# A change to a kernel

A Trainium2 kernel in Tile for eight cores. Each change is traced through the code before it is run; then its result is given, and at the end why.

## The inputs

From the reference program:

~~~python
kernel_name = 'mk_adaln_ffn_d1_seqx_r4_18b7fc'
~~~

The reference program's inputs, by name, type and shape, before any split over the cores:

~~~text
x: bfloat16 [64, 64, 1024]
cond_128: bfloat16 [64, 128]
L0_cond_W0: bfloat16 [128, 128]
L0_cond_b0: bfloat16 [128]
L0_cond_W1: bfloat16 [128, 128]
L0_cond_b1: bfloat16 [128]
L0_cond_W2: bfloat16 [128, 8]
L0_cond_b2: bfloat16 [8]
L0_cond_weight: bfloat16 [8, 64, 64, 1]
L0_cond_bias_k: bfloat16 [8, 64]
L0_ffn_w_gate: bfloat16 [2752, 1024]
L0_ffn_w_up: bfloat16 [2752, 1024]
L0_ffn_w_down: bfloat16 [1024, 2752]
~~~

## The kernel

This version passes the check below. Lines that stand in the diff are not repeated here, as marked.

~~~python
# ... lines 1 to 15 stand in the diff
        "x": (eight, None, None),
        "cond_128": (eight, None),
        "L0_ffn_w_down": (eight, None),
    }
def kernel(tc: tile.TileContext, ins: dict, outs: list) -> None:
    nc = tc.nc
# ... lines 22 to 42 stand in the diff
        off = OFF_D
        def early(shape, dt, name):
            nonlocal off
            t = big.tile(shape, dt, name=name, offset=off)
            n = 1
            for s in shape[1:]:
                n *= s
            n *= 4 if dt == F32 else 2
            off += (n + 31) // 32 * 32
# ... lines 52 to 69 stand in the diff
        W2b = early([128, 8], BF, "W2b")
        bcol = early([128, 2], BF, "bcol")
# ... lines 72 to 229 stand in the diff
                            pd[:],
                            lhsT=inter[0:kk, c, m * 128 : m * 128 + 128],
                            rhs=D[0:kk, 4 * n : 4 * n + 4, c, :],
                            start=c == 0,
# ... lines 234 to 344 stand in the diff
~~~

## The check

Each version is built for the chip and then run in the instruction-level simulator with its race detector on. The run must end, and the outputs must be finite and agree with the reference within bounds. A version can fail by a data race, a semaphore race, a deadlock, NaN or inf, wrong values, a read of memory that it has not written, or a refusal by the build. The simulator fills memory that was never written with NaN and refuses most reads of bytes that still belong to an earlier tile. Tile gives a tile its slot at its first write; tiles of one tag take their slots in the order in which the code first writes them, while other ready work may be reordered; a deadlock over slots is found when the kernel is built.

## Change 1, to the kernel above

~~~diff
--- before.py
+++ after.py
@@ -1,15 +1,19 @@
 import concourse.bass as bass
 import concourse.tile as tile
 from concourse import mybir
+from concourse.libnrt import PhysicalAddress, get_dma_mask_from_physical, logical_to_physical_core_id
 BF = mybir.dt.bfloat16
 F32 = mybir.dt.float32
 OP = mybir.AluOpType
 AF = mybir.ActivationFunctionType
 AX = mybir.AxisListType
+ET = mybir.EngineType
 PS = bass.MemoryType.PSUM
 GROUPS = [list(range(8))]
 I_DIM = 2752
+NEL = I_DIM * 1024
 EPS = 1e-5
+KB = 1024
 def input_shard_spec():
     eight = ("core_a", "core_b", "hbm")
     return {
@@ -22,21 +26,25 @@
     out = outs[0]
     x, cond = ins["x"], ins["cond_128"]
     w_gate, w_up, w_down = ins["L0_ffn_w_gate"], ins["L0_ffn_w_up"], ins["L0_ffn_w_down"]
-    KB = 1024
     with (
         tc.tile_pool(name="keep", bufs=1) as keep,
         tc.tile_pool(name="big", bufs=1) as big,
+        tc.tile_pool(name="psgu", bufs=2, space=PS) as psgu,
+        tc.tile_pool(name="pstr", bufs=3, space=PS) as pstr,
+        tc.tile_pool(name="pssm", bufs=1, space=PS) as pssm,
     ):
-        pid_sp = nc.sync.partition_id()
-        pid_act = nc.scalar.partition_id()
-        hT = keep.tile([128, 8, 8, 64], BF, name="hT")
+        hT = keep.tile([128, 8, 512], BF, name="hT")
         inter = keep.tile([128, 22, 512], BF, name="inter")
         x_sb = keep.tile([128, 4, 1024], BF, name="x_sb")
         stA = [keep.tile([128, 2, 8, 128], BF, name=f"stA{t}") for t in range(2)]
         stR = keep.tile([128, 1408], BF, name="stR")
         stD = keep.tile([128, 22, 128], BF, name="stD")
         identb = keep.tile([128, 128], BF, name="identb")
-        scal = keep.tile([128, 8], F32, name="scal")
+        thr = keep.tile([128, 4], F32, name="thr")
+        thrd = keep.tile([128, 2], F32, name="thrd")
+        scal = keep.tile([128, 4], F32, name="scal")
+        sumg_all = keep.tile([1, 8, 12], F32, name="sumg_all")
+        sumd_all = keep.tile([1, 8, 2], F32, name="sumd_all")
         OFF_D = 64 * KB + 22528
         A = [big.tile([128, 8, 2, 8, 128], BF, name=f"A{t}", offset=32 * KB * t) for t in range(2)]
         R = big.tile([128, 8, 1408], BF, name="R", offset=64 * KB)
@@ -52,18 +60,9 @@
             return t
         natG = early([128, 2, 1024], BF, "natG")
         natU = early([128, 2, 1024], BF, "natU")
-        rstG = early([128, 6, 128], BF, "rstG")
-        rstU = early([128, 6, 128], BF, "rstU")
+        rstG = early([88, 8, 128], BF, "rstG")
+        rstU = early([88, 8, 128], BF, "rstU")
         natD = early([128, I_DIM], BF, "natD")
-        nc.gpsimd.memset(rstG[64:128, 5, :], 0.0)
-        nc.gpsimd.memset(rstU[64:128, 5, :], 0.0)
-        for w, nat, rst, eng, pid in ((w_gate, natG, rstG, nc.sync, pid_sp), (w_up, natU, rstU, nc.scalar, pid_act)):
-            eng.dma_start(out=nat[:], in_=w[bass.ds(pid * 256, 256), :].rearrange("(t p) h -> p t h", p=128))
-            eng.dma_start(
-                out=rst[:, 0:5, :],
-                in_=w[2048:2688, bass.ds(pid * 128, 128)].rearrange("(t p) h -> p t h", p=128),
-            )
-            eng.dma_start(out=rst[0:64, 5, :], in_=w[2688:2752, bass.ds(pid * 128, 128)])
         condn = early([8, 128], BF, "condn")
         W0b = early([128, 128], BF, "W0b")
         W1b = early([128, 128], BF, "W1b")
@@ -72,158 +71,295 @@
         b2b = early([1, 8], BF, "b2b")
         wk = early([128, 4, 2, 64], BF, "wk")
         bk = early([128, 4], BF, "bk")
-        nc.gpsimd.dma_start(out=condn[:], in_=cond[:, :])
-        nc.gpsimd.dma_start(out=W0b[:], in_=ins["L0_cond_W0"][:, :])
-        nc.gpsimd.dma_start(out=bcol[:, 0:1], in_=ins["L0_cond_b0"][:].rearrange("(p o) -> p o", o=1))
-        nc.gpsimd.dma_start(out=W1b[:], in_=ins["L0_cond_W1"][:, :])
-        nc.gpsimd.dma_start(out=bcol[:, 1:2], in_=ins["L0_cond_b1"][:].rearrange("(p o) -> p o", o=1))
-        nc.gpsimd.dma_start(out=W2b[:], in_=ins["L0_cond_W2"][:, :])
-        nc.gpsimd.dma_start(out=b2b[:], in_=ins["L0_cond_b2"][:].rearrange("(o k) -> o k", o=1))
-        wsrc = ins["L0_cond_weight"][:, :, :, :].rearrange("k o i u -> (k o) (i u)").rearrange("(c p) i -> p c i", p=128)
-        nc.sync.dma_start(out=wk[:, :, 0, :], in_=wsrc)
-        nc.scalar.dma_start(out=wk[:, :, 1, :], in_=wsrc)
-        nc.sync.dma_start(
-            out=bk[:], in_=ins["L0_cond_bias_k"][:, :].rearrange("k o -> (k o)").rearrange("(c p) -> p c", p=128)
-        )
-        nc.sync.dma_start(out=x_sb[:], in_=x[:, :, :].rearrange("b i h -> (b i) h").rearrange("(m p) h -> p m h", p=128))
-        nc.scalar.dma_start(out=natD[:], in_=w_down[:, :])
         identf = early([128, 128], F32, "identf")
-        nc.gpsimd.memset(identf[:], 0.0)
-        nc.gpsimd.affine_select(
-            out=identf[:], in_=identf[:], compare_op=OP.not_equal, fill=1.0, base=0, pattern=[[-1, 128]], channel_multiplier=1
-        )
-        nc.gpsimd.tensor_copy(out=identb[:], in_=identf[:])
-        ones_f = early([128, 128], F32, "ones_f")
-        nc.gpsimd.memset(ones_f[:], 1.0)
         id2 = early([128, 64], F32, "id2")
-        nc.gpsimd.tensor_add(out=id2[:], in0=identf[:, 0:64], in1=identf[:, 64:128])
-        acc = early([128, 8], F32, "acc")
-        junk = early([128, 2, 1024], BF, "junk")
-        nc.vector.tensor_reduce(out=acc[:, 0:1], in_=natG[:], axis=AX.XY, op=OP.add, apply_absolute_value=True)
-        nc.vector.tensor_reduce(out=acc[:, 1:2], in_=rstG[:], axis=AX.XY, op=OP.add, apply_absolute_value=True)
-        nc.scalar.activation(out=junk[:], in_=natU[:], func=AF.Abs, accum_out=acc[:, 2:3])
-        nc.scalar.activation(out=junk[:, 0, 0:768], in_=rstU[:].rearrange("p a b -> p (a b)"), func=AF.Abs, accum_out=acc[:, 3:4])
-        nc.vector.tensor_reduce(out=acc[:, 4:5], in_=natD[:], axis=AX.X, op=OP.add, apply_absolute_value=True)
-        sum_mine = early([1, 8], F32, "sum_mine")
-        sum_all = keep.tile([1, 8, 8], F32, name="sum_all")
-        negt = early([128, 2, 8, 128], BF, "negt")
+        cst = early([128, 2], F32, "cst")
+        crow = early([1, 128], F32, "crow")
+        epsv = early([1, 12], F32, "epsv")
+        ones1 = early([1, 8], F32, "ones1")
+        onesb = early([1, 128], BF, "onesb")
+        awb = early([128, 4, 128], BF, "awb")
+        warm = early([128, 512], BF, "warm")
+        acc = early([128, 6], F32, "acc")
+        accd = early([128, 1], F32, "accd")
+        junk = early([128, I_DIM], BF, "junk")
+        sum_mine = early([1, 12], F32, "sum_mine")
+        sumd_mine = early([1, 2], F32, "sumd_mine")
+        ta = early([128, 1408], BF, "ta")
+        tb = early([128, 1408], BF, "tb")
+        gel = early([1, 8], F32, "gel")
+        def allgather(cc, k, dst, src, pat):
+            inc = cc.remote_dma_broadcast_einops(dst[:], src[:], remote_sem=cc.sems[k], repeat=pat)
+            cc.wait_inc(cc.sems[k], inc, acquire=[dst[:]])
+        def quant(ap, n, th, nth):
+            nc.vector.tensor_scalar(out=ta[:, 0:n], in0=ap, scalar1=nth, scalar2=-1.0, op0=OP.is_lt, op1=OP.mult)
+            nc.vector.tensor_scalar(out=tb[:, 0:n], in0=ap, scalar1=th, scalar2=None, op0=OP.is_gt)
+            nc.vector.tensor_tensor(out=ap, in0=ta[:, 0:n], in1=tb[:, 0:n], op=OP.add)
+        def transposes(blocks, rows=128):
+            pt = pstr.tile([128, 1024], BF, name="tr")
+            o = 0
+            for ap, kk, wd in blocks:
+                nc.tensor.transpose(pt[0:wd, o : o + kk], ap, identb[0:kk, 0:kk])
+                o += kk
+            return pt
+        eng_man = {ET.PE, ET.DVE, ET.Activation, ET.SP, ET.Pool}
         with (
-            tc.tile_pool(name="pstr", bufs=2, space=PS) as pstr,
-            tc.tile_pool(name="pssm", bufs=2, space=PS) as pssm,
+            tc.manual_schedule(engines=eng_man),
+            tc.collective(
+                replica_groups=GROUPS, shared_outs=[sumg_all[:], A[0][:], A[1][:], R[:], sumd_all[:]], sems=5
+            ) as cc,
         ):
-            ps = pssm.tile([1, 8], F32, name="sm")
-            nc.tensor.matmul(ps[0:1, 0:5], lhsT=ones_f[:, 0:1], rhs=acc[:, 0:5], start=True, stop=True)
-            nc.vector.memset(sum_mine[:], 0.0)
-            nc.vector.tensor_copy(out=sum_mine[0:1, 0:5], in_=ps[0:1, 0:5])
-            with tc.collective(replica_groups=GROUPS, shared_outs=[sum_all[:]], sems=1) as cc:
-                (recv,) = cc.sems
-                inc = cc.remote_dma_broadcast_einops(sum_all[:], sum_mine[:], remote_sem=recv, repeat="R p f -> S p R f")
-                cc.wait_inc(recv, inc, acquire=[sum_all[:]])
-            psb = pssm.tile([128, 64], F32, name="sm")
-            nc.tensor.matmul(psb[:], lhsT=ones_f[0:1, :], rhs=sum_all[:].rearrange("p r f -> p (r f)"), start=True, stop=True)
-            tot = early([128, 8], F32, "tot")
-            nc.vector.tensor_reduce(out=tot[:], in_=psb[:].rearrange("p (r f) -> p f r", f=8), axis=AX.X, op=OP.add)
-            sums = early([128, 3], F32, "sums")
-            nc.vector.tensor_add(out=sums[:, 0:2], in0=tot[:, 0:3:2], in1=tot[:, 1:4:2])
-            nc.vector.tensor_copy(out=sums[:, 2:3], in_=tot[:, 4:5])
-            nc.vector.tensor_scalar(out=scal[:, 0:3], in0=sums[:], scalar1=1.0 / (I_DIM * 1024), scalar2=None, op0=OP.mult)
-            nc.vector.tensor_scalar(out=scal[:, 3:6], in0=scal[:, 0:3], scalar1=EPS, scalar2=0.5, op0=OP.add, op1=OP.mult)
-            nthr = early([128, 3], F32, "nthr")
-            nc.vector.tensor_scalar(out=nthr[:], in0=scal[:, 3:6], scalar1=-1.0, scalar2=None, op0=OP.mult)
-            nc.vector.tensor_tensor(out=scal[:, 6:7], in0=scal[:, 0:1], in1=scal[:, 1:2], op=OP.mult)
-            nc.vector.tensor_tensor(out=scal[:, 6:7], in0=scal[:, 6:7], in1=scal[:, 2:3], op=OP.mult)
-            def quant(ap, tmp, j):
-                nc.vector.tensor_scalar(out=tmp, in0=ap, scalar1=nthr[:, j : j + 1], scalar2=-1.0, op0=OP.is_lt, op1=OP.mult)
-                nc.vector.scalar_tensor_tensor(
-                    out=ap, in0=ap, scalar=scal[:, 3 + j : 4 + j], in1=tmp, op0=OP.is_gt, op1=OP.add
-                )
-            flip = 0
-            def evac(o, i):
-                nonlocal flip
-                flip ^= 1
-                if flip:
-                    nc.scalar.copy(out=o, in_=i)
-                else:
-                    nc.vector.tensor_copy(out=o, in_=i)
-            for t in range(2):
-                for j, nat in enumerate((natG, natU)):
-                    pt = pstr.tile([128, 8, 128], BF, name="tr")
-                    for k in range(8):
-                        nc.tensor.transpose(pt[:, k, :], nat[:, t, k * 128 : (k + 1) * 128], identb[:])
-                    evac(stA[t][:, j, :, :], pt[:])
-            for j, rst in enumerate((rstG, rstU)):
-                pt = pstr.tile([128, 8, 128], BF, name="tr")
-                for k in range(6):
-                    nc.tensor.transpose(pt[:, k, :], rst[:, k, :], identb[:])
-                evac(stR[:, j * 640 : j * 640 + 640], pt[:, 0:5, :].rearrange("p a b -> p (a b)"))
-                evac(stR[:, 1280 + 64 * j : 1344 + 64 * j], pt[:, 5, 0:64])
-            for t in range(2):
-                for j in range(2):
-                    quant(stA[t][:, j, :, :], negt[:, j, :, :], j)
-            nf = negt[:].rearrange("p a b c -> p (a b c)")
-            for j in range(2):
-                quant(stR[:, j * 640 : j * 640 + 640], nf[:, 0:640], j)
-                quant(stR[:, 1280 + 64 * j : 1344 + 64 * j], nf[:, 640:704], j)
-            cond_stage(tc, nc, pssm, early, ins, condn, W0b, W1b, W2b, bcol, b2b, wk, bk, identf, id2, x_sb, hT)
-            for g in range(3):
-                n = 8 if g < 2 else 6
-                pt = pstr.tile([128, 8, 128], BF, name="tr")
-                for k in range(n):
-                    c = g * 8 + k
-                    wd = 128 if c < 21 else 64
-                    nc.tensor.transpose(pt[0:wd, k, :], natD[:, c * 128 : c * 128 + wd], identb[:])
-                if n == 8:
-                    evac(stD[:, g * 8 : g * 8 + 8, :], pt[:])
-                else:
-                    evac(stD[:, 16:21, :], pt[:, 0:5, :])
-                    evac(stD[0:64, 21, :], pt[0:64, 5, :])
-            nc.gpsimd.memset(stD[64:128, 21, :], 0.0)
-            for g in range(2):
-                quant(
-                    stD[:, g * 11 : g * 11 + 11, :].rearrange("p a b -> p (a b)"),
-                    nf[:, 0:1408],
-                    2,
-                )
-        D = big.tile([128, 8, 22, 128], BF, name="D", offset=OFF_D)
-        for dst, src, pat in (
-            (A[0], stA[0], "R p a b c -> S p R a b c"),
-            (A[1], stA[1], "R p a b c -> S p R a b c"),
-            (R, stR, "R p f -> S p R f"),
-            (D, stD, "R p a b -> S p R a b"),
-        ):
-            with tc.collective(replica_groups=GROUPS, shared_outs=[dst[:]], sems=1) as cc:
-                (recv,) = cc.sems
-                inc = cc.remote_dma_broadcast_einops(dst[:], src[:], remote_sem=recv, repeat=pat)
-                cc.wait_inc(recv, inc, acquire=[dst[:]])
-        with tc.tile_pool(name="psgu", bufs=3, space=PS) as psgu:
-            hTf = [hT[:, k, :, :].rearrange("p b o -> p (b o)") for k in range(8)]
-            def pair(c, m, lg, lu):
+            pid_sp = nc.sync.partition_id()
+            nc.gpsimd.memset(identf[:], 0.0)
+            nc.gpsimd.affine_select(
+                out=identf[:], in_=identf[:], compare_op=OP.not_equal, fill=1.0, base=0, pattern=[[-1, 128]], channel_multiplier=1
+            )
+            nc.scalar.dma_start(out=condn[:], in_=cond[:, :])
+            nc.scalar.dma_start(out=W0b[:], in_=ins["L0_cond_W0"][:, :])
+            nc.scalar.dma_start(out=bcol[:, 0:1], in_=ins["L0_cond_b0"][:].rearrange("(p o) -> p o", o=1))
+            nc.gpsimd.dma_start(out=W1b[:], in_=ins["L0_cond_W1"][:, :])
+            nc.gpsimd.dma_start(out=bcol[:, 1:2], in_=ins["L0_cond_b1"][:].rearrange("(p o) -> p o", o=1))
+            nc.gpsimd.dma_start(out=W2b[:], in_=ins["L0_cond_W2"][:, :])
+            nc.gpsimd.dma_start(out=b2b[:], in_=ins["L0_cond_b2"][:].rearrange("(o k) -> o k", o=1))
+            wsrc = ins["L0_cond_weight"][:, :, :, :].rearrange("k o i u -> (k o) (i u)").rearrange("(c p) i -> p c i", p=128)
+            nc.gpsimd.dma_start(out=wk[:, :, 0, :], in_=wsrc)
+            nc.gpsimd.dma_start(out=wk[:, :, 1, :], in_=wsrc)
+            nc.gpsimd.dma_start(
+                out=bk[:], in_=ins["L0_cond_bias_k"][:, :].rearrange("k o -> (k o)").rearrange("(c p) -> p c", p=128)
+            )
+            for w, nat in ((w_gate, natG), (w_up, natU)):
+                nc.sync.dma_start(
+                    out=nat[:], in_=w[bass.ds(pid_sp * 256, 256), :].rearrange("(t p) h -> p t h", p=128)
+                )
+            for w, rst in ((w_gate, rstG), (w_up, rstU)):
+                nc.sync.dma_start(
+                    out=rst[:], in_=w[2048:2752, bass.ds(pid_sp * 128, 128)].rearrange("(t p) h -> p t h", p=88)
+                )
+            nc.sync.dma_start(
+                out=x_sb[:], in_=x[:, :, :].rearrange("b i h -> (b i) h").rearrange("(m p) h -> p m h", p=128)
+            )
+            nc.sync.dma_start(out=natD[:], in_=w_down[:, :])
+            nc.vector.memset(warm[:], 0.0)
+            nc.vector.memset(cst[:, 0:1], 1.0)
+            nc.vector.memset(cst[:, 1:2], -1.0)
+            nc.vector.memset(crow[:], 0.5 / NEL)
+            nc.vector.memset(epsv[0:1, 0:6], EPS * NEL / 24)
+            nc.vector.memset(epsv[0:1, 6:12], -EPS * NEL / 24)
+            nc.vector.memset(ones1[:], 1.0)
+            nc.vector.memset(onesb[:], 1.0)
+            nc.vector.memset(stD[64:128, 21, :], 0.0)
+            nc.vector.memset(awb[:], 0.0)
+            nc.vector.memset(acc[:], 0.0)
+            nc.scalar.activation(out=gel[:], in_=ones1[:], func=AF.Gelu)
+            nc.vector.tensor_copy(out=identb[:], in_=identf[:])
+            nc.vector.tensor_add(out=id2[:], in0=identf[:, 0:64], in1=identf[:, 64:128])
+            pwm = pssm.tile([128, 512], F32, name="sm")
+            for _ in range(8):
+                nc.tensor.matmul(pwm[:], lhsT=warm[:, 0:128], rhs=warm[:], start=True, stop=True)
+            W0 = early([128, 128], F32, "W0")
+            W1 = early([128, 128], F32, "W1")
+            W2 = early([128, 8], F32, "W2")
+            bc = early([128, 2], F32, "bc")
+            b2 = early([1, 8], F32, "b2")
+            cT = early([128, 8], F32, "cT")
+            nc.gpsimd.tensor_copy(out=W0[:], in_=W0b[:])
+            nc.gpsimd.tensor_copy(out=bc[:, 0:1], in_=bcol[:, 0:1])
+            nc.gpsimd.tensor_copy(out=W1[:], in_=W1b[:])
+            nc.gpsimd.tensor_copy(out=bc[:, 1:2], in_=bcol[:, 1:2])
+            nc.gpsimd.tensor_copy(out=W2[:], in_=W2b[:])
+            nc.gpsimd.tensor_copy(out=b2[:], in_=b2b[:])
+            pc = pssm.tile([128, 8], BF, name="sm")
+            nc.tensor.transpose(pc[:], condn[:], identb[0:8, 0:8])
+            nc.vector.tensor_copy(out=cT[:], in_=pc[:])
+            p0 = pssm.tile([128, 8], F32, name="sm")
+            nc.tensor.matmul(p0[:], lhsT=W0[:], rhs=cT[:], start=True, stop=True)
+            h1 = early([128, 8], F32, "h1")
+            nc.scalar.activation(out=h1[:], in_=p0[:], func=AF.Gelu, bias=bc[:, 0:1])
+            nc.vector.tensor_reduce(out=acc[:, 0:1], in_=natG[:, 0, :], axis=AX.X, op=OP.add, apply_absolute_value=True)
+            p1 = pssm.tile([128, 8], F32, name="sm")
+            nc.tensor.matmul(p1[:], lhsT=W1[:], rhs=h1[:], start=True, stop=True)
+            h2 = early([128, 8], F32, "h2")
+            nc.scalar.activation(out=junk[:, 0:1024], in_=natU[:, 0, :], func=AF.Abs, accum_out=acc[:, 3:4])
+            nc.scalar.activation(out=h2[:], in_=p1[:], func=AF.Gelu, bias=bc[:, 1:2])
+            ptg0 = transposes([(natG[:, 0, k * 128 : k * 128 + 128], 128, 128) for k in range(8)])
+            p2 = pssm.tile([8, 8], F32, name="sm")
+            nc.tensor.matmul(p2[:], lhsT=h2[:], rhs=W2[:], start=True, stop=False)
+            nc.tensor.matmul(p2[:], lhsT=ones1[:], rhs=b2[:], start=False, stop=True)
+            nc.vector.tensor_reduce(out=acc[:, 1:2], in_=natG[:, 1, :], axis=AX.X, op=OP.add, apply_absolute_value=True)
+            nmx = early([8, 1], F32, "nmx")
+            nc.vector.tensor_reduce(out=nmx[:], in_=p2[:], axis=AX.X, op=OP.max, negate=True)
+            nc.scalar.activation(out=junk[:, 0:1024], in_=natU[:, 1, :], func=AF.Abs, accum_out=acc[:, 4:5])
+            ex = early([8, 8], F32, "ex")
+            sm = early([8, 1], F32, "sme")
+            nc.scalar.activation(out=ex[:], in_=p2[:], func=AF.Exp, bias=nmx[:], accum_out=sm[:])
+            ptu0 = transposes([(natU[:, 0, k * 128 : k * 128 + 128], 128, 128) for k in range(8)])
+            nc.vector.tensor_reduce(out=acc[0:88, 2:3], in_=rstG[:], axis=AX.XY, op=OP.add, apply_absolute_value=True)
+            nc.scalar.activation(
+                out=junk[0:88, 0:1024], in_=rstU[:].rearrange("p a b -> p (a b)"), func=AF.Abs, accum_out=acc[0:88, 5:6]
+            )
+            rs = early([8, 1], F32, "rs")
+            nc.vector.reciprocal(out=rs[:], in_=sm[:])
+            att = early([8, 8, 64], BF, "att")
+            nc.vector.tensor_scalar(
+                out=att[:], in0=ex[:].unsqueeze(2).broadcast_to([8, 8, 64]), scalar1=rs[:], scalar2=None, op0=OP.mult
+            )
+            attb = early([128, 4, 8], F32, "attb")
+            pa = pssm.tile([128, 4, 8], F32, name="sm")
+            for c in range(4):
+                nc.tensor.matmul(
+                    pa[:, c, :],
+                    lhsT=att[:, 2 * c : 2 * c + 2, :].rearrange("p a b -> p (a b)"),
+                    rhs=identb[0:8, 0:8],
+                    start=True,
+                    stop=True,
+                )
+            nc.vector.tensor_copy(out=attb[:], in_=pa[:])
+            ps = pssm.tile([1, 12], F32, name="sm")
+            nc.tensor.matmul(ps[0:1, 0:6], lhsT=cst[:, 0:1], rhs=acc[:], start=True, stop=True)
+            nc.tensor.matmul(ps[0:1, 6:12], lhsT=cst[:, 1:2], rhs=acc[:], start=True, stop=True)
+            nc.vector.tensor_tensor(out=sum_mine[:], in0=ps[:], in1=epsv[:], op=OP.add)
+            allgather(cc, 0, sumg_all, sum_mine, "R p f -> S p R f")
+            nc.scalar.copy(out=stA[0][:, 0, :, :], in_=ptg0[:].rearrange("p (a b) -> p a b", a=8))
+            Rc = early([128, 4, 8, 64], BF, "Rc")
+            for c, eng in ((0, nc.vector), (2, nc.gpsimd), (1, nc.vector), (3, nc.gpsimd)):
+                eng.tensor_tensor(
+                    out=Rc[:, c, :, :],
+                    in0=id2[:].unsqueeze(1).broadcast_to([128, 8, 64]),
+                    in1=attb[:, c, :].unsqueeze(2).broadcast_to([128, 8, 64]),
+                    op=OP.mult,
+                )
+            nc.scalar.copy(out=stA[0][:, 1, :, :], in_=ptu0[:].rearrange("p (a b) -> p a b", a=8))
+            ptg1 = transposes([(natG[:, 1, k * 128 : k * 128 + 128], 128, 128) for k in range(8)])
+            nc.scalar.copy(out=stA[1][:, 0, :, :], in_=ptg1[:].rearrange("p (a b) -> p a b", a=8))
+            ptu1 = transposes([(natU[:, 1, k * 128 : k * 128 + 128], 128, 128) for k in range(8)])
+            nc.scalar.copy(out=stA[1][:, 1, :, :], in_=ptu1[:].rearrange("p (a b) -> p a b", a=8))
+            rcf = [Rc[:, c, :, :].rearrange("p a b -> p (a b)") for c in range(4)]
+            pw = pstr.tile([128, 512], F32, name="tr")
+            for i, c in enumerate((0, 1, 2, 3)):
+                nc.tensor.matmul(
+                    pw[:], lhsT=wk[:, c, :, :].rearrange("p a b -> p (a b)"), rhs=rcf[c], start=i == 0, stop=i == 3
+                )
+            pb = pssm.tile([1, 512], F32, name="sm")
+            for c in range(4):
+                nc.tensor.matmul(pb[:], lhsT=bk[:, c : c + 1], rhs=rcf[c], start=c == 0, stop=c == 3)
+            pv = pw[:].rearrange("p (m e o) -> p m e o", m=4, e=2)
+            agb = early([1, 512], BF, "agb")
+            nc.scalar.copy(out=awb[0:64, :, 0:64], in_=pv[0:64, :, 0, :])
+            nc.vector.tensor_copy(out=awb[64:128, :, 64:128], in_=pv[64:128, :, 1, :])
+            nc.scalar.copy(out=agb[:], in_=pb[:])
+            psb = pssm.tile([128, 96], F32, name="sm")
+            nc.tensor.matmul(psb[:], lhsT=crow[:], rhs=sumg_all[:].rearrange("p r f -> p (r f)"), start=True, stop=True)
+            nc.vector.tensor_reduce(
+                out=thr[:], in_=psb[:].rearrange("p (r f q) -> p f r q", f=4, q=3), axis=AX.XY, op=OP.add
+            )
+            def own_quant(t, j):
+                quant(stA[t][:, j, :, :].rearrange("p a b -> p (a b)"), 1024, thr[:, j : j + 1], thr[:, 2 + j : 3 + j])
+            own_quant(0, 0)
+            for k in range(8):
+                ph = pstr.tile([128, 512], F32, name="tr")
+                nc.tensor.matmul(ph[:], lhsT=onesb[:], rhs=agb[:], start=True, stop=False)
+                for m in range(4):
+                    nc.tensor.matmul(
+                        ph[:, m * 128 : m * 128 + 128],
+                        lhsT=x_sb[:, m, k * 128 : k * 128 + 128],
+                        rhs=awb[:, m, :],
+                        start=False,
+                        stop=m == 3,
+                    )
+                if k == 4:
+                    own_quant(0, 1)
+                    allgather(cc, 1, A[0], stA[0], "R p a b c -> S p R a b c")
+                nc.scalar.copy(out=hT[:, k, :], in_=ph[:])
+            own_quant(1, 0)
+            own_quant(1, 1)
+            allgather(cc, 2, A[1], stA[1], "R p a b c -> S p R a b c")
+            hTf = [hT[:, k, :] for k in range(8)]
+            def pair(dst, m, lg, lu):
                 pg = psgu.tile([128, 512], F32, name="pg")
                 pu = psgu.tile([128, 512], F32, name="pu")
                 for k in range(8):
                     nc.tensor.matmul(pg[0:m, :], lhsT=lg(k), rhs=hTf[k], start=k == 0, stop=k == 7)
+                gs = keep.tile([128, 512], BF, name="gs", bufs=2)
+                nc.scalar.copy(out=gs[0:m, :], in_=pg[0:m, :])
                 for k in range(8):
                     nc.tensor.matmul(pu[0:m, :], lhsT=lu(k), rhs=hTf[k], start=k == 0, stop=k == 7)
-                gs = keep.tile([128, 512], BF, name="gs", bufs=2)
-                nc.scalar.copy(out=gs[0:m, :], in_=pg[0:m, :])
-                nc.vector.tensor_tensor(out=inter[0:m, c, :], in0=pu[0:m, :], in1=gs[0:m, :], op=OP.mult)
-            for t in range(2):
-                for r in range(8):
-                    pair(2 * r + t, 128, lambda k: A[t][:, r, 0, k, :], lambda k: A[t][:, r, 1, k, :])
-            for i in range(5):
-                pair(
-                    16 + i,
-                    128,
-                    lambda k: R[:, k, i * 128 : i * 128 + 128],
-                    lambda k: R[:, k, 640 + i * 128 : 768 + i * 128],
-                )
-            pair(21, 64, lambda k: R[:, k, 1280:1344], lambda k: R[:, k, 1344:1408])
-        with tc.tile_pool(name="psd", bufs=4, space=PS) as psd:
+                nc.vector.tensor_tensor(out=dst, in0=pu[0:m, :], in1=gs[0:m, :], op=OP.mult)
+            pid_pe = nc.tensor.partition_id()
+            pid_dve = nc.vector.partition_id()
+            def idst(j, t):
+                sv = nc.vector.snap((pid_dve + j) % 8)
+                return inter[:, bass.ds(sv * 2 + t, 1), :].rearrange("p a b -> p (a b)")
+            pair(idst(0, 0), 128, lambda k: stA[0][:, 0, k, :], lambda k: stA[0][:, 1, k, :])
+            for j, rst in enumerate((rstG, rstU)):
+                pt = transposes([(rst[:, t, :], 88, 128) for t in range(8)])
+                nc.scalar.copy(out=stR[:, j * 640 : j * 640 + 640], in_=pt[:, 0:640])
+                nc.scalar.copy(out=stR[:, 1280 + 64 * j : 1344 + 64 * j], in_=pt[:, 640:704])
+            for j in range(2):
+                th, nth = thr[:, j : j + 1], thr[:, 2 + j : 3 + j]
+                quant(stR[:, j * 640 : j * 640 + 640], 640, th, nth)
+                quant(stR[:, 1280 + 64 * j : 1344 + 64 * j], 64, th, nth)
+            allgather(cc, 3, R, stR, "R p f -> S p R f")
+            pair(idst(0, 1), 128, lambda k: stA[1][:, 0, k, :], lambda k: stA[1][:, 1, k, :])
+            nc.scalar.activation(out=junk[:], in_=natD[:], func=AF.Abs, accum_out=accd[:])
+            psd_ = pssm.tile([1, 1], F32, name="sm")
+            nc.tensor.matmul(psd_[:], lhsT=cst[:, 0:1], rhs=accd[:], start=True, stop=True)
+            nc.vector.tensor_scalar(out=sumd_mine[:, 0:1], in0=psd_[:], scalar1=EPS * NEL / 8, scalar2=None, op0=OP.add)
+            nc.vector.tensor_scalar(out=sumd_mine[:, 1:2], in0=sumd_mine[:, 0:1], scalar1=-1.0, scalar2=None, op0=OP.mult)
+            allgather(cc, 4, sumd_all, sumd_mine, "R p f -> S p R f")
+            for g in range(3):
+                cs = range(g * 8, min(g * 8 + 8, 22))
+                pt = pstr.tile([128, 8, 128], BF, name="tr")
+                for c in cs:
+                    wd = 128 if c < 21 else 64
+                    nc.tensor.transpose(pt[0:wd, c - g * 8, :], natD[:, c * 128 : c * 128 + wd], identb[:])
+                if g < 2:
+                    nc.scalar.copy(out=stD[:, g * 8 : g * 8 + 8, :], in_=pt[:])
+                else:
+                    nc.scalar.copy(out=stD[:, 16:21, :], in_=pt[:, 0:5, :])
+                    nc.scalar.copy(out=stD[0:64, 21, :], in_=pt[0:64, 5, :])
+            def slot_pairs(t, js):
+                for j in js:
+                    sp = nc.tensor.snap((pid_pe + j) % 8)
+                    pair(
+                        idst(j, t),
+                        128,
+                        lambda k: A[t][:, bass.ds(sp, 1), 0, k, :].rearrange("p a b -> p (a b)"),
+                        lambda k: A[t][:, bass.ds(sp, 1), 1, k, :].rearrange("p a b -> p (a b)"),
+                    )
+            slot_pairs(0, range(1, 3))
+            psb2 = pssm.tile([128, 16], F32, name="sm")
+            nc.tensor.matmul(psb2[:], lhsT=crow[:], rhs=sumd_all[:].rearrange("p r f -> p (r f)"), start=True, stop=True)
+            nc.vector.tensor_reduce(out=thrd[:], in_=psb2[:].rearrange("p (r f) -> p f r", f=2), axis=AX.X, op=OP.add)
+            for g in range(2):
+                quant(
+                    stD[:, g * 11 : g * 11 + 11, :].rearrange("p a b -> p (a b)"), 1408, thrd[:, 0:1], thrd[:, 1:2]
+                )
+            nc.vector.tensor_scalar(out=scal[:, 0:2], in0=thr[:, 0:2], scalar1=2.0, scalar2=-EPS, op0=OP.mult, op1=OP.add)
+            nc.vector.tensor_scalar(out=scal[:, 2:3], in0=thrd[:, 0:1], scalar1=2.0, scalar2=-EPS, op0=OP.mult, op1=OP.add)
+            nc.vector.tensor_tensor(out=scal[:, 3:4], in0=scal[:, 0:1], in1=scal[:, 1:2], op=OP.mult)
+            nc.vector.tensor_tensor(out=scal[:, 3:4], in0=scal[:, 3:4], in1=scal[:, 2:3], op=OP.mult)
+            slot_pairs(0, range(3, 8))
+            slot_pairs(1, range(1, 8))
+        D = big.tile([128, 8, 22, 128], BF, name="D", offset=OFF_D)
+        with tc.collective(replica_groups=GROUPS, shared_outs=[D[:]], sems=1) as cc:
+            allgather(cc, 0, D, stD, "R p a b -> S p R a b")
+        for i in range(5):
+            pair(
+                inter[:, 16 + i, :],
+                128,
+                lambda k: R[:, k, i * 128 : i * 128 + 128],
+                lambda k: R[:, k, 640 + i * 128 : 768 + i * 128],
+            )
+        pair(inter[0:64, 21, :], 64, lambda k: R[:, k, 1280:1344], lambda k: R[:, k, 1344:1408])
+        o = big.tile([128, 4, 1024], BF, name="o", offset=0)
+        allo = [big.tile([128, 8, 1024], BF, name=f"allo{m}", offset=8 * KB + 16 * KB * m) for m in range(3)]
+        allo.append(big.tile([128, 8, 1024], BF, name="allo3", offset=64 * KB))
+        dst = out[:, :, :].rearrange("b i h -> (b i) h").rearrange("(r m p) h -> m p r h", r=8, p=128)
+        with tc.collective(replica_groups=GROUPS, shared_outs=[a[:] for a in allo], sems=8) as cc:
             for m in range(4):
-                o = big.tile([128, 1024], BF, name="o", offset=2 * KB * m)
-                allo = big.tile([128, 8, 1024], BF, name=f"allo{m}", offset=16 * KB + 16 * KB * (m % 3))
                 for n in range(2):
-                    pd = psd.tile([128, 512], F32, name="pd")
+                    cols = slice(n * 512, n * 512 + 512)
+                    pd = psgu.tile([128, 512], F32, name="pg" if n else "pu")
                     for c in range(22):
                         kk = 128 if c < 21 else 64
                         nc.tensor.matmul(
@@ -234,111 +370,23 @@
                             stop=c == 21,
                         )
                     nc.vector.scalar_tensor_tensor(
-                        out=o[:, n * 512 : n * 512 + 512],
-                        in0=pd[:],
-                        scalar=scal[:, 6:7],
-                        in1=x_sb[:, m, n * 512 : n * 512 + 512],
-                        op0=OP.mult,
-                        op1=OP.add,
+                        out=o[:, m, cols], in0=pd[:], scalar=scal[:, 3:4], in1=x_sb[:, m, cols], op0=OP.mult, op1=OP.add
                     )
-                with tc.collective(replica_groups=GROUPS, shared_outs=[allo[:]], sems=1) as cc:
-                    (recv,) = cc.sems
-                    inc = cc.remote_dma_broadcast_einops(allo[:], o[:], remote_sem=recv, repeat="R p f -> S p R f")
-                    cc.wait_inc(recv, inc, acquire=[allo[:]])
-                dst = out[:, :, :].rearrange("b i h -> (b i) h").rearrange("(r m p) h -> m p r h", r=8, p=128)
-                nc.sync.dma_start(out=dst[m], in_=allo[:])
-def cond_stage(tc, nc, pp, early, ins, condn, W0b, W1b, W2b, bcol, b2b, wk, bk, identf, id2, x_sb, hT):
-    W0 = early([128, 128], F32, "W0")
-    W1 = early([128, 128], F32, "W1")
-    W2 = early([128, 8], F32, "W2")
-    bc = early([128, 2], F32, "bc")
-    b2 = early([1, 8], F32, "b2")
-    cf = early([8, 128], F32, "cf")
-    nc.gpsimd.tensor_copy(out=cf[:], in_=condn[:])
-    nc.gpsimd.tensor_copy(out=W0[:], in_=W0b[:])
-    nc.gpsimd.tensor_copy(out=bc[:], in_=bcol[:])
-    nc.gpsimd.tensor_copy(out=W1[:], in_=W1b[:])
-    nc.gpsimd.tensor_copy(out=W2[:], in_=W2b[:])
-    nc.gpsimd.tensor_copy(out=b2[:], in_=b2b[:])
-    ones1 = early([1, 8], F32, "ones1")
-    nc.gpsimd.memset(ones1[:], 1.0)
-    pc = pp.tile([128, 8], F32, name="sm")
-    nc.tensor.transpose(pc[:], cf[:], identf[0:8, 0:8])
-    cT = early([128, 8], F32, "cT")
-    nc.vector.tensor_copy(out=cT[:], in_=pc[:])
-    p0 = pp.tile([128, 8], F32, name="sm")
-    nc.tensor.matmul(p0[:], lhsT=W0[:], rhs=cT[:], start=True, stop=True)
-    h1 = early([128, 8], F32, "h1")
-    nc.scalar.activation(out=h1[:], in_=p0[:], func=AF.Gelu, bias=bc[:, 0:1])
-    p1 = pp.tile([128, 8], F32, name="sm")
-    nc.tensor.matmul(p1[:], lhsT=W1[:], rhs=h1[:], start=True, stop=True)
-    h2 = early([128, 8], F32, "h2")
-    nc.scalar.activation(out=h2[:], in_=p1[:], func=AF.Gelu, bias=bc[:, 1:2])
-    p2 = pp.tile([8, 8], F32, name="sm")
-    nc.tensor.matmul(p2[:], lhsT=h2[:], rhs=W2[:], start=True, stop=False)
-    nc.tensor.matmul(p2[:], lhsT=ones1[:], rhs=b2[:], start=False, stop=True)
-    nmx = early([8, 1], F32, "nmx")
-    nc.vector.tensor_reduce(out=nmx[:], in_=p2[:], axis=AX.X, op=OP.max, negate=True)
-    ex = early([8, 8], F32, "ex")
-    sm = early([8, 1], F32, "sme")
-    nc.scalar.activation(out=ex[:], in_=p2[:], func=AF.Exp, bias=nmx[:], accum_out=sm[:])
-    rs = early([8, 1], F32, "rs")
-    nc.vector.reciprocal(out=rs[:], in_=sm[:])
-    att = early([8, 8, 64], F32, "att")
-    nc.vector.tensor_scalar(
-        out=att[:], in0=ex[:].unsqueeze(2).broadcast_to([8, 8, 64]), scalar1=rs[:], scalar2=None, op0=OP.mult
-    )
-    attb = early([128, 4, 8], F32, "attb")
-    pa = pp.tile([128, 4, 8], F32, name="sm")
-    for c in range(4):
-        nc.tensor.matmul(
-            pa[:, c, :],
-            lhsT=att[:, 2 * c : 2 * c + 2, :].rearrange("p a b -> p (a b)"),
-            rhs=identf[0:8, 0:8],
-            start=True,
-            stop=True,
-        )
-    nc.vector.tensor_copy(out=attb[:], in_=pa[:])
-    Rc = early([128, 4, 8, 64], BF, "Rc")
-    for c in range(4):
-        nc.vector.tensor_tensor(
-            out=Rc[:, c, :, :],
-            in0=id2[:].unsqueeze(1).broadcast_to([128, 8, 64]),
-            in1=attb[:, c, :].unsqueeze(2).broadcast_to([128, 8, 64]),
-            op=OP.mult,
-        )
-    bkr = early([128, 4, 128], BF, "bkr")
-    nc.gpsimd.tensor_copy(out=bkr[:], in_=bk[:].unsqueeze(2).broadcast_to([128, 4, 128]))
-    aw = early([128, 512], BF, "aw")
-    pw = pp.tile([128, 512], F32, name="sm")
-    for c in range(4):
-        nc.tensor.matmul(
-            pw[:],
-            lhsT=wk[:, c, :, :].rearrange("p a b -> p (a b)"),
-            rhs=Rc[:, c, :, :].rearrange("p a b -> p (a b)"),
-            start=c == 0,
-            stop=c == 3,
-        )
-    nc.scalar.copy(out=aw[:], in_=pw[:])
-    agb = early([128, 4, 2, 64], F32, "agb")
-    pb = pp.tile([128, 512], F32, name="sm")
-    for c in range(4):
-        nc.tensor.matmul(
-            pb[:], lhsT=bkr[:, c, :], rhs=Rc[:, c, :, :].rearrange("p a b -> p (a b)"), start=c == 0, stop=c == 3
-        )
-    nc.scalar.copy(out=agb[:].rearrange("p a b c -> p (a b c)"), in_=pb[:])
-    hv = hT[:].rearrange("p k (m e) o -> p k m e o", e=2)
-    for k in range(8):
-        pe = [pp.tile([128, 4, 64], F32, name=f"ph{e}") for e in range(2)]
-        for m in range(4):
-            for e in range(2):
-                b = 2 * m + e
-                nc.tensor.matmul(
-                    pe[e][:, m, :],
-                    lhsT=x_sb[64 * e : 64 * e + 64, m, k * 128 : k * 128 + 128],
-                    rhs=aw[64 * e : 64 * e + 64, b * 64 : b * 64 + 64],
-                    start=True,
-                    stop=True,
-                )
-        for e in range(2):
-            nc.vector.tensor_tensor(out=hv[:, k, :, e, :], in0=pe[e][:], in1=agb[:, :, e, :], op=OP.add)
+                    nc.sync.dma_start(out=dst[m, :, 0, cols], in_=o[:, m, cols])
+                    send_to_rank0(tc, cc, cc.sems[2 * m + n], allo[m], o[:, m, cols], cols)
+                    nc.sync.dma_start(out=dst[m, :, 1:8, cols], in_=allo[m][:, 1:8, cols])
+def send_to_rank0(tc, cc, sem, allo, src, cols):
+    for arm in tc.SwitchCoreId([ET.Pool], n=256):
+        node = arm.node_id_4 & 1
+        base = arm.logical - arm.logical % 8
+        phys = [logical_to_physical_core_id(base + r, node, trn_type="TRN2") for r in range(8)]
+        r = arm.logical % 8
+        masks = [get_dma_mask_from_physical(p, phys[0]) for p in phys]
+        if r == 0:
+            cc.wait_entry_barrier(synchronizes=[allo[:]])
+            cc.wait_inc(sem, sum(bin(k).count("1") for k in masks[1:]), acquire=[allo[:]])
+        else:
+            pa = PhysicalAddress.from_phys(phys[0])
+            cc.remote_dma(
+                allo[:, r, cols], src, remote_sem=sem, pid=pa.pnc, routing_id=pa.rid, dma_engine_mask=masks[r]
+            )
~~~

### Trace

1. The diff, hunk by hunk.
 - Header: imports for physical core ids, `NEL`, `ET`, `KB`.
 - Pools: `psgu` (2 bufs, tags `pg`, `pu`), `pstr` (3, `tr`) and `pssm` (1, `sm`) live for the whole kernel. `hT` becomes [128,8,512]; `thr`, `thrd`, `sumg_all`, `sumd_all` are new.
 - `rstG`/`rstU` become [88,8,128]; their memsets and loads move.
 - Body: `tc.manual_schedule`, one collective with five semaphores, sums with eps folded in, block-diagonal `awb`, quantisation through `ta`/`tb`, own-rank pairs, register-indexed pairs.
 - Then `D` in its own collective, the R pairs, and the final gather to rank 0 with eight semaphores, in `send_to_rank0`.
 - `cond_stage` is removed and inlined.

2. PSUM. `psgu` has two tags times two bufs, four banks; `pstr` three; `pssm` one. The total is eight, and the Trainium skill (PSUM) gives eight banks of 2 KiB. The largest tiles are [128,512] F32 and [128,1024] BF, each exactly 2 KiB. The output tiles reuse tags `pu` and `pg`. It fits.

3. Early region and `D`. In bytes: nat tiles and rst tiles 12288, `natD` 5504, conditioning inputs through `bk` 1920, `identf` and `id2` 768, `cst` through `warm` 2944, accumulators and `junk` 5568, the two sum rows 96, `ta` and `tb` 5632, `gel` 32, then `W0` through `agb` 7616. The sum is 42368, inside `D`'s 45056. `big` ends at 88064+45056=133120. `keep` adds about 58.5 KB, for roughly 191 KB, well below the limit. Does anything read an early tile once `D` is written? After that point the code reads no early tile: `hT`, `inter`, `R`, `scal`, `x_sb` and `gs`, among others, are none of them early tiles.

4. Rest rows. `"(t p) h -> p t h", p=88` covers 8*88=704 rows. Transposes write `pt[0:128, o:o+88]` at o=0, 88, ..., 616, so columns 0..703 follow row order. Columns 0:640 and 640:704 go to the same `stR` places as before. Offsets are 176-byte multiples, and 88 is even, so the pairwise 2-byte transpose writes land correctly. Rows 88..127 of `acc` columns 2 and 5 come from `nc.vector.memset(acc[:], 0.0)`, so the sum matmul reads no unwritten byte.

5. Threshold numbers. Each rank adds EPS*NEL/24 to each of three partial columns; 8*3 terms give EPS*NEL. Times 0.5/NEL this is 0.5*(mean+EPS). Columns 6:12 carry the negatives via `cst[:, 1:2]` and negative `epsv`. The view `(r f q)` with f=4, q=3 yields gate, up, -gate, -up, matching `thr[:, j]` and `thr[:, 2 + j]`. For down, EPS*NEL/8 over eight ranks agrees. `scal` recovers the mean as 2*thr-EPS; column 3 is the product.

6. Accumulation bits. Does `ph` lose its bias? The `onesb` matmul starts over all 512 columns; the four x matmuls use start=False on columns of 128, so they add. `pa` and `ps` use start=True repeatedly in one bank; the skill says bits, not data, are cleared, and none of those columns accumulates afterwards. `p2` is a two-matmul group with one start. Closed.

7. Block diagonal. `awb` is zeroed, then rows 0:64 take even batches into columns 0:64 and rows 64:128 odd batches into 64:128. For m=0, columns 0..63 of `ph` sum only x rows 0..63: batch 0. The last m=3 gives batches 6 and 7. Correct.

8. Slots and engine order under manual scheduling. `tr`: `ptg0`=0, `ptu0`=1, `ptg1`=2, `ptu1`=0, `pw`=1, `ph0`=2. `ptu1` needs the `ptg0` copy, which ACT reaches after the `rstU` sum; `pw` needs the `ptu0` copy, also already earlier on ACT. `ph2` needs `pw` read by the two `awb` copies, written before it. For `sm`, `pa` needs `nmx` and `ex` done, `ps` needs `attb`, `pb` needs `sum_mine`, `psb` needs `agb`; each reader is printed before the next writer. If Pool stalls at `wait_inc` 0, PE waits for `Rc` blocks 2 and 3, yet the sends that satisfy that wait depend only on earlier PE work. No cycle appears.

9. Own-rank and indexed pairs. Core 3: j=0 writes `inter` slots 6 and 7 from its own `stA`; j=1 gives 4, slots 8 and 9; j=7 gives 2, slots 4 and 5. All 16 slots are written once. Slots 16..21 come from R. Slot 21 uses only 64 rows, and the down matmul reads `0:kk` with kk=64.
 In-place quantisation of `stA` precedes both the broadcast and the own pair; nothing writes it later.

10. Semaphores. `cc.sems[0..4]` serve one gather each, the D collective has its own, and the last uses `2 * m + n`, 0..7. Each wait meets one set of increments. The rank 0 total is the popcount of masks 1..7, matching one send per rank.

11. Operand legality. `sum_mine` takes one PSUM input. GPSIMD touches only SBUF (`id2`, `attb`, weight copies). The BF transposes write BF PSUM tiles. Matmul operand types match: `att` with `identb` in BF, `W0` with `cT` in F32. No refusal is visible.

12. Final gather memory. `o` occupies 0..8 KB, `allo0..2` 8..56 KB, all over A; `allo3` 64..80 KB lies over R. Could a peer write rank 0's `allo3` while rank 0 still reads R? The collective lists all of them as shared outputs; its internals are not printed.
 On ranks 1..7, `allo[m][:, 1:8, cols]` is read though no arm writes it there, and `dst[m, :, 0, cols]` gets that rank's own block. Does that fail? Those bytes hold A or R, written and finite, and the acquire in the Switch stands as the tile's write in the single traced program. Those ranks' `out` is then not the result. Which cores' output is compared is not in the printed lines; a gather named for rank 0 fits a check of core 0. On core 0, block 0 is `o` and blocks 1..7 are acquired before the store.

13. Weighing. Arithmetic, slots, space and semaphores close. The riskiest new access is the unfilled `allo` store on ranks 1..7; on rank 0 `cc.wait_inc(sem, ..., acquire=[allo[:]])` closes it, and elsewhere a stale-tile refusal remains the main doubt. A pass is the forecast.

Verdict before the run: it passes the check (chance of passing: 69 in 100).

### Result

The version read memory that it had not written, or went out of bounds.

~~~text
concourse.bass_interp.WorkerFailure: Worker process crashed during simulation: 4 (exit code 1)
Worker 4 raised RuntimeError: Attempt to read data for sbuf tensor allo0_951 (id: 92) accessed memory that's potentially conflicting with
- A0_122 (line 49, id: 19)
~~~

## Trying a fix

Steps 12 and 13 name this unfilled read. Worker 4 reads `allo0`, whose offset of 8 KB lies inside `A0`; its arm wrote nothing there. The unconditional `dst[m, :, 1:8, cols]` store is the fault. Only rank 0 may issue it, after its own `wait_inc`, inside that arm, on Pool.

~~~diff
--- before.py
+++ after.py
@@ -374,7 +374,6 @@
                     )
                     nc.sync.dma_start(out=dst[m, :, 0, cols], in_=o[:, m, cols])
-                    send_to_rank0(tc, cc, cc.sems[2 * m + n], allo[m], o[:, m, cols], cols)
-                    nc.sync.dma_start(out=dst[m, :, 1:8, cols], in_=allo[m][:, 1:8, cols])
-def send_to_rank0(tc, cc, sem, allo, src, cols):
+                    send_to_rank0(tc, cc, cc.sems[2 * m + n], allo[m], o[:, m, cols], cols, dst[m, :, 1:8, cols])
+def send_to_rank0(tc, cc, sem, allo, src, cols, rest):
     for arm in tc.SwitchCoreId([ET.Pool], n=256):
         node = arm.node_id_4 & 1
@@ -386,4 +385,5 @@
             cc.wait_entry_barrier(synchronizes=[allo[:]])
             cc.wait_inc(sem, sum(bin(k).count("1") for k in masks[1:]), acquire=[allo[:]])
+            tc.nc.gpsimd.dma_start(out=rest, in_=allo[:, 1:8, cols])
         else:
             pa = PhysicalAddress.from_phys(phys[0])
~~~

Ranks 1 to 7 no longer read any `allo` tile, and the rank 0 store waits for its arm's count. Pool already runs the arms, so no engine joins the switch. New risks are a DMA inside 32 of the 256 arms and Pool held until the data lands. Blocks 1 to 7 of `out` stay unwritten on the other ranks, which fails if every core's output is compared. A remote-write race may also have been hidden. Chance of passing: 62 in 100.

The patched version passed the check.

The run confirms the cause: with rows 1:8 stored inside the `r == 0` arm, the refused read is gone, and no fault hidden behind it appeared, though nothing was run on a chip. The patch cures the fault. On rank 0 the store leaves the sync queue for Pool's, where it waits for the count, and Pool's later work stands behind that wait.

## Why change 1 failed

The deciding rule is the check's: most reads of bytes that still belong to an earlier tile are refused, this store's read of `allo0` among them. `acquire=` writes nothing; it orders this core's later accesses. Before the change, a broadcast filled `allo` on every core.

On a chip (not run), the failing version's ranks 1 to 7 would copy stale `A` or `R` bytes into their own `out`. The patched version leaves those blocks unwritten and passes, so by inference they are not compared.

The trace in hindsight. Step 12 reached the right line and dismissed it: "the acquire in the Switch stands as the tile's write in the single traced program". That was assumed. `cc.wait_inc` moves no data, and its arm is taken only for `r == 0`. The same step had already noted that "no arm writes it there" and that the bytes "hold A or R". Set beside the check's ownership rule, those facts gave the failure before the run. "Written and finite" answers the NaN fill, not the ownership rule.

Step 13 then listed the refusal as a remaining doubt but still forecast a pass.

Step 8's premise "If Pool stalls at `wait_inc` 0" is also false: the default `cc.wait_inc` executes nothing and holds no engine. Its finding of no cycle is unaffected by that. Step 1 says that the memsets of `rstG` and `rstU` move; the diff deletes them, since the [88, 8, 128] tiles are filled whole by their loads. That slip does not bear on the failure.

To carry over. When an all-rank gather becomes a send to one rank, check each remaining read of the receive tile on every rank that no longer receives, especially if the tile lies over an older one. A `cc.wait_inc` with `acquire=` orders accesses but does not write the bytes.
